# A change to a kernel

A Trainium2 kernel in raw Bass. Each change is traced through the code before it is run; then its result is given, and at the end why.

## The inputs

From the reference program:

~~~python
kernel_name = 'mk_cond_resid_d4_seqx_r4_8db887'
~~~

The reference program's inputs, by name, type and shape:

~~~text
x: float32 [4, 512, 256]
cond_8: float32 [4, 8]
L0_cond_weight: float32 [8, 256, 256]
L0_cond_mask: float32 [256, 256]
L0_cond_bias: float32 [256]
L1_cond_W_up: float32 [8, 512, 256]
L1_cond_b_up: float32 [8, 512]
L1_cond_W_gate: float32 [8, 512, 256]
L1_cond_b_gate: float32 [8, 512]
L1_cond_W_down: float32 [8, 256, 512]
L1_cond_b_down: float32 [8, 256]
L2_cond_skill_gate: float32 [8, 256, 1024]
L2_cond_skill_up: float32 [8, 256, 1024]
L2_cond_skill_down: float32 [8, 1024, 256]
L2_cond_shared_gate: float32 [256, 1024]
L2_cond_shared_up: float32 [256, 1024]
L2_cond_shared_down: float32 [1024, 256]
L3_cond_W_base: float32 [256, 256]
L3_cond_b_base: float32 [256]
L3_cond_As: float32 [8, 16, 256]
L3_cond_Bs: float32 [8, 256, 16]
~~~

## The kernel

This version passes the check below. Parts that the changes do not touch are left out, as marked.

~~~python
from contextlib import ExitStack
import numpy as np
import concourse.bass as bass
from concourse import mybir
F32 = mybir.dt.float32
F32R = mybir.dt.float32r
I32 = mybir.dt.int32
BF16 = mybir.dt.bfloat16
ALU = mybir.AluOpType
ACT = mybir.ActivationFunctionType
AX = mybir.AxisListType
P = 128
B, T, D = 4, 512, 256
E = 8
CB = D // P
H1, H2 = 512, 1024
TILES1, TILES2 = H1 // P, H2 // P
UNITS2 = 3
WT = 3 * D
DOWN0 = 2 * D
W0_PIECES = [(m, first, 2) for m in range(CB) for first in range(0, E, 2)]
PE_EXPERTS = 5
RAW = 8
SPLIT = 4
AHEAD = 2
RANK = 16
LORA_SCALE = 32.0 / RANK
MOE_SCALE = 1.0 / 12
WARMUP = 15
ROUTE_OFF = -3.0e38
C_COND, C_REP, C_B0, C_B3, C_REV, NCOLS = 0, 32, 36, 38, 40, 64
BU, BG, BD, NB1 = 0, TILES1, 2 * TILES1, 2 * TILES1 + CB
BLOCKS = [(1, 0, 0), (2, 0, 0), (2, 0, 1)]
for row in range(1, B):
    BLOCKS += [(1, row, 0), (2, row - 1, 2), (2, row, 0), (2, row, 1)]
BLOCKS += [(2, B - 1, 2)]
SIZE = [TILES1 if layer == 1 else TILES2 for layer, _, _ in BLOCKS]
FIRST = [sum(SIZE[:k]) for k in range(len(BLOCKS))]
NT = sum(SIZE)
TILES = [(n, k, i, *BLOCKS[k]) for k in range(len(BLOCKS)) for i, n in enumerate(range(FIRST[k], FIRST[k] + SIZE[k]))]
def block_at(layer, row, unit=0):
    return BLOCKS.index((layer, row, unit))
def build(nc, x_d, w0_d, mask_d, w1_d, b1_d, w2_d, base_d, lora_a_d, lora_b_d, out_d):
    ctx = ExitStack()
    with ctx:
        def sb(name, shape, dt=F32):
            return ctx.enter_context(nc.sbuf_tensor(name, shape, dt))
        def psum(name, shape):
            return ctx.enter_context(nc.psum_tensor(name, shape, F32))
        def sem(name):
            return ctx.enter_context(nc.semaphore(name))
        primed = sb("primed", [P, len(BLOCKS) + 1])
        rep_scaled = sb("rep_scaled", [P, B])
        b1 = sb("b1", [P, B, NB1])
        r_eq = sb("r_eq", [P, B, E])
        r_rank = sb("r_rank", [P, B, E])
        r_one = sb("r_one", [P, 2, B, E])
        r_cond2 = sb("r_cond2", [P, B, E])
        r_exp = sb("r_exp", [P, B, E])
# ... lines 60 to 77 left out
        act = sb("act", [P, 2, T])
        hid = sb("hid", [P, 2, T])
        hid_hi = sb("hid_hi", [P, 2, T], F32R)
        hid_lo = sb("hid_lo", [P, 2, T], F32R)
        raw = sb("raw", [P, RAW, WT])
        w_hi = sb("w_hi", [P, SPLIT, WT], F32R)
        w_lo = sb("w_lo", [P, SPLIT, WT], F32R)
        cols_w0 = sb("cols_w0", [P, NCOLS + CB * E * D])
        mask = sb("mask", [P, CB * D])
        w0_sum = sb("w0_sum", [P, CB * D])
        w0_masked = sb("w0_masked", [P, CB * D])
        w0_hi = sb("w0_hi", [P, CB * D], F32R)
        w0_lo = sb("w0_lo", [P, CB * D], F32R)
        base = sb("base", [P, CB * D])
        w3 = sb("w3", [P, B, CB * D])
        w3_hi = sb("w3_hi", [P, B, CB * D], F32R)
        w3_lo = sb("w3_lo", [P, B, CB * D], F32R)
        diag = sb("diag", [P, E, P])
        lora_bw_hi = sb("lora_bw_hi", [P, B, D], F32R)
        lora_bw_lo = sb("lora_bw_lo", [P, B, D], F32R)
        lora_a = sb("lora_a", [P, D])
        lora_a_hi = sb("lora_a_hi", [P, D], F32R)
        lora_a_lo = sb("lora_a_lo", [P, D], F32R)
        lora_b = sb("lora_b", [P, D])
        zeros = sb("zeros", [P, 2 * P], BF16)
        ident = sb("ident", [P, P])
        act_ps = psum("act_ps", [P, 2, T])
        lin_ps = psum("lin_ps", [P, 2, T])
        acc_ps = psum("acc_ps", [P, CB, T])
        aux_ps = psum("aux_ps", [P, CB, T])
        x_in = [sem(f"x_in{b}") for b in range(B)]
        w0_in = [sem(f"w0_in{q}") for q in range(len(W0_PIECES))]
        mask_in = sem("mask_in")
        b1_in = [sem(f"b1_in{b}") for b in range(B)]
        lora_b_in = sem("lora_b_in")
        lora_a_in = sem("lora_a_in")
        base_in = sem("base_in")
        raw_in = [sem(f"raw_in{s}") for s in range(RAW)]
        out_stored = sem("out_stored")
        route = sem("route")
        route_exp = sem("route_exp")
        expert_ready = sem("expert_ready")
        ident_ready = sem("ident_ready")
        zeros_ready = sem("zeros_ready")
        primed_ready = sem("primed_ready")
        diag_ready = sem("diag_ready")
        w0_row0_done = sem("w0_row0_done")
        w0_step = sem("w0_step")
        w0_part_step = sem("w0_part_step")
        x1_part_added = sem("x1_part_added")
        x1_part_hi = sem("x1_part_hi")
        w0_masked_ready = sem("w0_masked_ready")
        w0_hi_ready = sem("w0_hi_ready")
        w0_lo_ready = sem("w0_lo_ready")
        l0_done = sem("l0_done")
        l0_added = sem("l0_added")
        x_hi_ready = [sem(f"x_hi_ready{layer}") for layer in range(4)]
        x_lo_ready = [sem(f"x_lo_ready{layer}") for layer in range(4)]
        w_hi_ready = sem("w_hi_ready")
        w_hi_c0_ready = sem("w_hi_c0_ready")
        w_lo_ready = sem("w_lo_ready")
        w_lo_c0_ready = sem("w_lo_c0_ready")
        act_done = sem("act_done")
        lin_done = sem("lin_done")
        act_ready = sem("act_ready")
        hid_ready = sem("hid_ready")
        hid_hi_ready = sem("hid_hi_ready")
        hid_lo_ready = sem("hid_lo_ready")
        down_done = sem("down_done")
        half_done = sem("half_done")
        unit_added = sem("unit_added")
        rep_scaled_ready = sem("rep_scaled_ready")
        lora_bw_ready = sem("lora_bw_ready")
        lora_bw_hi_ready = sem("lora_bw_hi_ready")
        lora_bw_lo_ready = sem("lora_bw_lo_ready")
        lora_a_hi_ready = sem("lora_a_hi_ready")
        lora_a_lo_ready = sem("lora_a_lo_ready")
        lora_done = sem("lora_done")
        w3_lora_ready = sem("w3_lora_ready")
        w3_ready = sem("w3_ready")
        w3_hi_ready = sem("w3_hi_ready")
        w3_lo_ready = sem("w3_lo_ready")
        l3_done = sem("l3_done")
        l3_added = sem("l3_added")
        x_flat = x[:, :, :, :].rearrange("p b c t -> p (b c t)")
        cols = cols_w0[:, 0:NCOLS]
        w0 = cols_w0[:, NCOLS:NCOLS + CB * E * D].rearrange("p (m e d) -> p m e d", m=CB, e=E)
        def x_part(t, b, c):
            return t[:, (b * CB + c) * T:(b * CB + c + 1) * T]
        def x_row(t, b):
            return t[:, b * CB * T:(b + 1) * CB * T]
        lora_bw = w3[:, :, 0:D]
        def w0_piece(m, g):
            return [q for q, (pm, first, count) in enumerate(W0_PIECES) if pm == m and first <= g < first + count][0]
        def w0_half(t, m):
            return t[:, m * CB * P:(m + 1) * CB * P]
        def cond(b, e):
            return cols[:, C_COND + b * E + e:C_COND + b * E + e + 1]
        def lora_bank(g):
            return [aux_ps[:, 0, :], aux_ps[:, 1, :], act_ps[:, 1, :], lin_ps[:, 1, :]][g]
        def l3_bank(b, m, t):
            if b < B - 1:
                return aux_ps[:, m, :]
            return [act_ps[:, 0, :], lin_ps[:, 0, :] if t == 0 else act_ps[:, 1, :]][m]
        L3_PIECES = [(b, m, 0, T) for b in range(B) for m in range(CB)][:-1] + [
            (B - 1, CB - 1, 0, T // 2), (B - 1, CB - 1, T // 2, T // 2)]
        def load_w0(queue, q):
            m, first, count = W0_PIECES[q]
            a = NCOLS + (m * E + first) * D if q else 0
            z = NCOLS + (m * E + first + count) * D
            queue.dma_start(cols_w0[:, a:z], w0_d[:, a:z]).then_inc(w0_in[q], 16)
        block = ctx.enter_context(nc.Block())
        @block.sync
        def _(sp):
            def load_tile(n, src):
                if n >= RAW:
                    sp.wait_ge(w_hi_ready, n - (RAW - 1))
                    sp.wait_ge(w_lo_ready, n - (RAW - 1))
                sp.dma_start(raw[:, n % RAW, :], src).then_inc(raw_in[n % RAW], 16)
            def store(first, end):
                for q in range(first, end):
                    b, m, t, count = L3_PIECES[q]
                    sp.wait_ge(l3_added, q + 1)
                    sp.dma_start(out_d[b, :, m, t:t + count], x[:, b, m, t:t + count]).then_inc(out_stored, 16)
            for q in (0, 1, 2, 3, 4, 5, 7):
                load_w0(sp, q)
            sp.wait_ge(expert_ready, 1)
            for n, k, i, layer, b, u in TILES:
                if i == 0 and (layer, b, u) == (2, 0, 1):
                    sp.wait_ge(expert_ready, 2)
                if i == 0 and u < 2:
                    e = sp.value_load(expert[0:1, u * B + b:u * B + b + 1], min_val=0, max_val=E - 1)
                if u == 2:
                    load_tile(n, w2_d[E, i, :, :])
                else:
                    w_d = w1_d if layer == 1 else w2_d
                    load_tile(n, w_d[bass.ds(e, 1), i, :, :].rearrange("a p n -> (a p) n"))
                if layer == 1 and i == 2:
                    sp.dma_start(b1[:, b, :], b1_d[bass.ds(e, 1), :, :].rearrange("a p n -> (a p) n")).then_inc(b1_in[b], 16)
                if n == 3:
                    sp.dma_start(lora_b[:, :], lora_b_d).then_inc(lora_b_in, 16)
                    sp.dma_start(lora_a[:, :], lora_a_d).then_inc(lora_a_in, 16)
                if n in (5, 10, 14):
                    r = {5: 1, 10: 2, 14: 3}[n]
                    sp.dma_start(x_row(x_flat, r), x_d[r]).then_inc(x_in[r], 16)
                if n == 8:
                    sp.dma_start(base[:, :], base_d).then_inc(base_in, 16)
                if (layer, u, i) == (2, 1, 5) and b >= 1 and b < B - 1:
                    store((b - 1) * CB, b * CB)
            store((B - 2) * CB, len(L3_PIECES))
            sp.wait_ge(out_stored, 16 * len(L3_PIECES))
        @block.tensor
        def _(pe):
            def product(out, hi, lo, cols_of, mov_hi, mov_lo, first, last, done=None, before=None):
                n = len(cols_of)
                for q, c in enumerate(cols_of):
                    if before is not None:
                        before(q)
                    pe.matmul(out, hi[:, c:c + P], mov_hi[q], start=first and q == 0, stop=False)
                    pe.matmul(out, hi[:, c:c + P], mov_lo[q], start=False, stop=False)
                    mm = pe.matmul(out, lo[:, c:c + P], mov_hi[q], start=False, stop=last and q == n - 1)
                if done is not None:
                    mm.then_inc(done, 1)
            def x_block(layer, b):
                def wait(c):
                    pe.wait_ge(x_hi_ready[layer], b * CB + c + 1)
                    pe.wait_ge(x_lo_ready[layer], b * CB + c + 1)
                return wait
            def up_block(n, c, xh, xl):
                hi, lo = w_hi[:, n % SPLIT, :], w_lo[:, n % SPLIT, :]
                if n == 0 and c == 0:
                    pe.wait_ge(w_hi_c0_ready, 1)
                else:
                    pe.wait_ge(w_hi_ready, n + 1)
                if c == 0:
                    if n >= 2:
                        pe.wait_ge(act_ready, n - 1)
                if n < 2 and c == 0:
                    pe.wait_ge(w_lo_c0_ready, n + 1)
                else:
                    pe.wait_ge(w_lo_ready, n + 1)
                product(act_ps[:, n % 2, :], hi, lo, [c * P], xh[c:c + 1], xl[c:c + 1], c == 0, c == CB - 1,
                        act_done if c == CB - 1 else None)
                if c == 0 and n >= 2:
                    pe.wait_ge(hid_ready, n - 1)
                product(lin_ps[:, n % 2, :], hi, lo, [D + c * P], xh[c:c + 1], xl[c:c + 1], c == 0, c == CB - 1,
                        lin_done if c == CB - 1 else None)
            def up(n, xh, xl, before=None):
                hi, lo = w_hi[:, n % SPLIT, :], w_lo[:, n % SPLIT, :]
                pe.wait_ge(w_hi_ready, n + 1)
                pe.wait_ge(w_lo_ready, n + 1)
                pe.wait_ge(act_ready, n - 1)
                if n == TILES1 + 1:
                    pe.wait_ge(w3_lora_ready, 3)
                product(act_ps[:, n % 2, :], hi, lo, [c * P for c in range(CB)], xh, xl, True, True, act_done, before)
                pe.wait_ge(hid_ready, n - 1)
                if n == TILES1 + 1:
                    pe.wait_ge(w3_lora_ready, B)
                product(lin_ps[:, n % 2, :], hi, lo, [D + c * P for c in range(CB)], xh, xl, True, True, lin_done)
            def down(n):
                _, k, i, _, _, _ = TILES[n]
                pe.wait_ge(hid_lo_ready, n + 1)
                hi, lo = w_hi[:, n % SPLIT, :], w_lo[:, n % SPLIT, :]
                split_end = n in (TILES1 - 1, NT - 1)
                for m in range(CB):
                    if n == 0:
                        pe.wait_ge(w0_masked_ready, m + 1)
                    if i == 0 and k >= 1:
                        pe.wait_ge(unit_added, (k - 1) * CB + m + 1)
# ... lines 287 to 289 left out
            def x_parts(b, hi=x_hi, lo=x_lo):
                return [x_part(hi, b, c) for c in range(CB)], [x_part(lo, b, c) for c in range(CB)]
            def sum_row0(m):
                experts = PE_EXPERTS if m == 0 else E
                for g in range(experts):
                    if g == W0_PIECES[w0_piece(m, g)][1]:
                        pe.wait_ge(w0_in[w0_piece(m, g)], 16)
                    pe.wait_ge(diag_ready, g + 1)
                    mm = pe.matmul(acc_ps[:, m, 0:D], diag[:, g, :], w0[:, m, g, :], start=g == 0,
                                   stop=g == experts - 1)
                mm.then_inc(w0_row0_done, 1)
            def layer0(b, m):
                xh, xl = x_parts(b % 2, x0_hi, x0_lo)
                if b == 1:
                    pe.wait_ge(w3_lora_ready, m + 1)
                if b >= 1:
                    pe.wait_ge(l0_added, (b - 1) * CB + m + 1)
                if b >= 2:
                    pe.wait_ge(l3_added, (b - 2) * CB + m + 1)
                pe.wait_ge(w0_hi_ready, b * CB + m + 1)
                pe.wait_ge(w0_lo_ready, b * CB + m + 1)
                product(aux_ps[:, m, :], w0_hi[:, :], w0_lo[:, :], [(m * CB + c) * P for c in range(CB)],
                        xh, xl, True, True, l0_done, x_block(0, b) if m == 0 else None)
# ... lines 313 to 328 left out
            def layer3(b, m):
                pe.wait_ge(w3_hi_ready, b + 1)
                pe.wait_ge(w3_lo_ready, b + 1)
                if b < B - 1:
                    pe.wait_ge(l0_added, (b + 2) * CB)
                xh, xl = x_parts(b)
                for _, _, t, count in [piece for piece in L3_PIECES if piece[:2] == (b, m)]:
                    product(l3_bank(b, m, t)[:, t:t + count], w3_hi[:, b, :], w3_lo[:, b, :],
                            [c * D + m * P for c in range(CB)], [v[:, t:t + count] for v in xh],
                            [v[:, t:t + count] for v in xl], True, True, l3_done, x_block(3, b) if m == 0 else None)
            def layer3_block(b, m, c):
                pe.wait_ge(w3_hi_ready, b + 1)
                pe.wait_ge(w3_lo_ready, b + 1)
                pe.wait_ge(l0_added, B * CB)
                x_block(3, b)(c)
                product(l3_bank(b, m, 0), w3_hi[:, b, :], w3_lo[:, b, :], [c * D + m * P], [x_part(x_hi, b, c)],
                        [x_part(x_lo, b, c)], c == 0, c == CB - 1, l3_done if c == CB - 1 else None)
            pe.wait_ge(zeros_ready, 1)
            for _ in range(WARMUP):
                pe.matmul(aux_ps[:, 1, 0:2 * P], zeros[:, 0:P], zeros[:, :], start=True, stop=True)
            sum_row0(0)
# ... lines 350 to 356 left out
            for n, k, i, layer, b, u in TILES[2:]:
# ... lines 358 to 363 left out
                else:
                    up(n, *x_parts(b), x_block(layer, b) if i == 0 else None)
                    if n < TILES1:
                        down(n - 2)
                    elif n < NT - 2:
                        down(n - 1)
                    elif n == NT - 1:
                        down(n - 2)
                        down(n - 1)
# ... lines 373 to 390 left out
            layer3(B - 1, 1)
        @block.scalar
        def _(act_e):
            def split_weights(n):
                act_e.wait_ge(raw_in[n % RAW], 16 * (n // RAW + 1))
                if n >= SPLIT:
                    act_e.wait_ge(down_done, n - (SPLIT - 1))
                act_e.activation(w_hi[:, n % SPLIT, :], raw[:, n % RAW, :], ACT.Copy).then_inc(w_hi_ready, 1)
            def split_weights0(part):
                if part == 0:
                    act_e.wait_ge(raw_in[0], 16)
                a, z = part * WT // 2, (part + 1) * WT // 2
                act_e.activation(w_hi[:, 0, a:z], raw[:, 0, a:z],
                                 ACT.Copy).then_inc(w_hi_c0_ready if part == 0 else w_hi_ready, 1)
            def activate(n, func, bias):
                act_e.wait_ge(act_done, n + 1)
                if n >= 2:
                    act_e.wait_ge(hid_ready, n - 1)
                act_e.activation(act[:, n % 2, :], act_ps[:, n % 2, :], func, bias=bias).then_inc(act_ready, 1)
            def split_hidden(n):
                act_e.wait_ge(hid_ready, n + 1)
                if n >= 2:
                    act_e.wait_ge(down_done, n - 1)
                act_e.activation(hid_hi[:, n % 2, :], hid[:, n % 2, :], ACT.Copy).then_inc(hid_hi_ready, 1)
            def split_w0(b, m):
                act_e.wait_ge(w0_masked_ready, b * CB + m + 1)
                if b >= 1:
                    act_e.wait_ge(l0_done, b * CB)
                act_e.activation(w0_half(w0_hi[:, :], m), w0_half(w0_masked[:, :], m), ACT.Copy).then_inc(w0_hi_ready, 1)
            def split_x0(b):
                act_e.wait_ge(x_in[b], 16)
                if b >= 2:
                    act_e.wait_ge(l0_done, (b - 1) * CB)
                for c in range(CB):
                    act_e.activation(x_part(x0_hi, b % 2, c), x_part(x_flat, b, c), ACT.Copy).then_inc(x_hi_ready[0], 1)
            def split_x(layer, b, c):
                if layer == 1:
                    act_e.wait_ge(l0_added, b * CB + c + 1)
                else:
                    act_e.wait_ge(unit_added, (block_at(1, b) if layer == 2 else block_at(2, b, 2)) * CB + c + 1)
                act_e.activation(x_part(x_hi, b, c), x_part(x_flat, b, c), ACT.Copy).then_inc(x_hi_ready[layer], 1)
            def split_x1(half):
                if half == 0:
                    act_e.wait_ge(x1_part_added, 1)
                else:
                    act_e.wait_ge(l0_added, 1)
                act_e.activation(x_part(x_hi, 0, 0)[:, half * T // 2:(half + 1) * T // 2],
                                 x[:, 0, 0, half * T // 2:(half + 1) * T // 2],
                                 ACT.Copy).then_inc(x1_part_hi if half == 0 else x_hi_ready[1], 1)
            def split_lora_bw(pair):
                act_e.wait_ge(lora_bw_ready, 2 * pair + 2)
                act_e.activation(lora_bw_hi[:, 2 * pair:2 * pair + 2, :], lora_bw[:, 2 * pair:2 * pair + 2, :],
                                 ACT.Copy).then_inc(lora_bw_hi_ready, 1)
            def copy_lora(g):
                pair, c = g // 2, g % 2
                act_e.wait_ge(lora_done, g + 1)
                act_e.activation(w3[:, 2 * pair:2 * pair + 2, c * D:(c + 1) * D],
                                 lora_bank(g).rearrange("p (b d) -> p b d", b=2), ACT.Copy).then_inc(w3_lora_ready, 1)
            def split_w3(b):
                act_e.wait_ge(w3_ready, b + 1)
                act_e.activation(w3_hi[:, b, :], w3[:, b, :], ACT.Copy).then_inc(w3_hi_ready, 1)
            def func_of(k):
                return ACT.Silu if BLOCKS[k][0] == 1 else ACT.Gelu_apprx_tanh
            def prime(k):
                act_e.activation(primed[:, k:k + 1], zeros[:, k:k + 1], func_of(k)).then_inc(primed_ready, 1)
            def diagonals():
                act_e.wait_ge(ident_ready, 1)
                act_e.wait_ge(w0_in[0], 16)
                for g in range(E):
                    act_e.activation(diag[:, g, :], ident[:, :], ACT.Copy, scale=cond(0, g)).then_inc(diag_ready, 1)
            act_e.wait_ge(zeros_ready, 1)
            act_e.activation(primed[:, len(BLOCKS):], zeros[:, 0:1], ACT.Exp).then_inc(primed_ready, 1)
            act_e.dma_start(mask[:, :], mask_d).then_inc(mask_in, 16)
            act_e.dma_start(x_row(x_flat, 0), x_d[0]).then_inc(x_in[0], 16)
            load_w0(act_e, 6)
            diagonals()
            act_e.wait_ge(route, 2)
            act_e.activation(r_exp[:, :, :], r_prob[:, :, :], ACT.Exp).then_inc(route_exp, 1)
            prime(0)
            split_x0(0)
            split_w0(0, 0)
            split_weights0(0)
            split_w0(0, 1)
            split_weights0(1)
            split_x1(0)
            split_x1(1)
            split_weights(1)
            split_x(1, 0, 1)
            split_weights(2)
            for n, k, i, layer, b, u in TILES:
                if layer == 1 and i == 0:
                    act_e.wait_ge(b1_in[b], 16)
                activate(n, func_of(k), b1[:, b, BU + i:BU + i + 1] if layer == 1 else 0.0)
                if n == 0:
                    split_weights(n + 3)
                if TILES1 <= n < NT - AHEAD:
                    split_weights(n + AHEAD)
                if k == 1 and i == SIZE[1] - 1:
                    split_w0(1, 0)
                    split_w0(1, 1)
                if k >= 2 and i == 1 and BLOCKS[k - 1][0] == 1:
                    split_x(2, BLOCKS[k - 1][1], 0)
                if k >= 2 and i == 1 and BLOCKS[k - 1][0] == 2 and BLOCKS[k - 1][2] == 2:
                    split_x(3, BLOCKS[k - 1][1], 0)
                if k == 2 and i == 4:
                    split_x(1, 1, 0)
                if (layer, u, i) == (2, 1, 3) and 1 <= b < B - 1:
                    split_x(1, b + 1, 0)
                if (layer, b, u, i) == (2, 0, 2, 7) or (layer, u, i) == (2, 0, 6) and b >= 1:
                    split_w3(b)
                if (layer, u, i) == (2, 2, 4) and b < B - 2:
                    split_w0(b + 2, 0)
                    split_w0(b + 2, 1)
                split_hidden(n)
                if n in (0, 1):
                    split_lora_bw(n)
                if n == 1:
                    act_e.wait_ge(lora_a_in, 16)
                    act_e.activation(lora_a_hi[:, :], lora_a[:, :], ACT.Copy).then_inc(lora_a_hi_ready, 1)
                if n == TILES1 - 2:
                    split_weights(n + AHEAD)
                if n == TILES1 - 1:
                    prime(1)
                    split_weights(n + AHEAD)
                    split_x(2, 0, 0)
                    split_x(2, 0, 1)
# ... lines 517 to 535 left out
        def _(dve):
            step = [0]
            def routed(ins):
                step[0] += 1
                ins.then_inc(route, 1)
                dve.wait_ge(route, step[0])
            c8 = cols[:, C_COND:C_COND + B * E].rearrange("p (b e) -> p b e", b=B)
            rev = cols[:, C_REV:C_REV + E].rearrange("p (a e) -> p a e", a=1).to_broadcast([P, B, E])
            def each(t):
                return t.rearrange("p (b a) -> p b a", a=1).to_broadcast([P, B, E])
            def pick(q, values):
                if q:
                    routed(dve.tensor_reduce(r_max[:, q, :], values, AX.X, ALU.max))
                routed(dve.tensor_tensor(r_eq[:, :, :], values, each(r_max[:, q, :]), ALU.is_ge))
                routed(dve.tensor_tensor(r_rank[:, :, :], r_eq[:, :, :], rev, ALU.mult))
                routed(dve.tensor_reduce(r_pick[:, q, :], r_rank[:, :, :], AX.X, ALU.max))
                routed(dve.tensor_tensor(r_one[:, q, :, :], rev, each(r_pick[:, q, :]), ALU.is_equal))
            def chosen(q):
                routed(dve.tensor_scalar(expert_f[:, q, :], r_pick[:, q, :], -1.0, float(E), ALU.mult, ALU.add))
                dve.tensor_copy(expert[:, q * B:(q + 1) * B], expert_f[:, q, :]).then_inc(expert_ready, 1)
            def routing_first():
                dve.wait_ge(w0_in[0], 16)
                routed(dve.tensor_reduce(r_max[:, 0, :], c8, AX.X, ALU.max))
                routed(dve.tensor_tensor(r_prob[:, :, :], c8, each(r_max[:, 0, :]), ALU.subtract))
                pick(0, c8)
                chosen(0)
            def routing_second():
                routed(dve.scalar_tensor_tensor(out=r_cond2[:, :, :].rearrange("p b e -> p (b e)"),
                                                in0=r_one[:, 0, :, :].rearrange("p b e -> p (b e)"), scalar=ROUTE_OFF,
                                                in1=cols[:, C_COND:C_COND + B * E], op0=ALU.mult, op1=ALU.add))
                pick(1, r_cond2[:, :, :])
                chosen(1)
            def routing_softmax():
                dve.wait_ge(route_exp, 1)
                routed(dve.tensor_reduce(r_sum[:, :], r_exp[:, :, :], AX.X, ALU.add))
                routed(dve.reciprocal(r_inv[:, :], r_sum[:, :]))
                routed(dve.tensor_tensor(r_prob[:, :, :], r_exp[:, :, :], each(r_inv[:, :]), ALU.mult))
                for q in range(2):
                    routed(dve.tensor_tensor(r_rank[:, :, :], r_prob[:, :, :], r_one[:, q, :, :], ALU.mult))
                    routed(dve.tensor_reduce(r_two[:, q, :], r_rank[:, :, :], AX.X, ALU.add))
            def routing_total():
                routed(dve.memset(unit_w[:, :, :], 1.0))
                routed(dve.tensor_tensor(r_tot[:, :], r_two[:, 0, :], r_two[:, 1, :], ALU.add))
                routed(dve.reciprocal(r_inv[:, :], r_tot[:, :]))
            def routing_weight(q):
                routed(dve.tensor_tensor(r_w[:, :, q], r_two[:, q, :], r_inv[:, :], ALU.mult))
                routed(dve.tensor_scalar(r_w12[:, :, q], r_w[:, :, q], MOE_SCALE, None, ALU.mult))
                routed(dve.scalar_tensor_tensor(out=unit_w[:, :, q], in0=r_w[:, :, q], scalar=1.0 - MOE_SCALE,
                                                in1=r_w12[:, :, q], op0=ALU.mult, op1=ALU.add))
            def halves(t):
                return t.rearrange("p (m d) -> p m d", m=CB)
            def sum_w0(b, g):
# ... lines 588 to 592 left out
                if g == 0:
                    if b >= 2:
                        dve.wait_ge(w0_masked_ready, b * CB)
                    ins = dve.tensor_scalar(halves(w0_sum[:, :]), w0[:, :, g, :], cond(b, g), None, ALU.mult)
                else:
                    dve.wait_ge(w0_step, (b - 1) * E + g)
                    ins = dve.scalar_tensor_tensor(out=halves(w0_sum[:, :]), in0=w0[:, :, g, :], scalar=cond(b, g),
                                                   in1=halves(w0_sum[:, :]), op0=ALU.mult, op1=ALU.add)
                ins.then_inc(w0_step, 1)
            def part_row0():
                part = w0_half(w0_sum[:, :], 0)
                for q, g in enumerate(range(PE_EXPERTS, E)):
                    dve.wait_ge(w0_in[w0_piece(0, g)], 16)
                    if q == 0:
                        ins = dve.tensor_scalar(part, w0[:, 0, g, :], cond(0, g), None, ALU.mult)
                    else:
                        dve.wait_ge(w0_part_step, q)
                        ins = dve.scalar_tensor_tensor(out=part, in0=w0[:, 0, g, :], scalar=cond(0, g), in1=part,
                                                       op0=ALU.mult, op1=ALU.add)
                    ins.then_inc(w0_part_step, 1)
                dve.wait_ge(w0_part_step, E - PE_EXPERTS)
                dve.wait_ge(w0_row0_done, 1)
                dve.tensor_tensor(part, acc_ps[:, 0, 0:D], part, ALU.add).then_inc(w0_part_step, 1)
            def mask_row0(m):
                if m == 0:
                    dve.wait_ge(mask_in, 16)
                    dve.wait_ge(w0_part_step, E - PE_EXPERTS + 1)
                    total = w0_half(w0_sum[:, :], 0)
                else:
                    dve.wait_ge(w0_row0_done, m + 1)
                    total = acc_ps[:, m, 0:D]
                dve.tensor_tensor(w0_half(w0_masked[:, :], m), total, w0_half(mask[:, :], m),
                                  ALU.mult).then_inc(w0_masked_ready, 1)
            def mask_w0(b):
                dve.wait_ge(w0_step, b * E)
                for m in range(CB):
                    dve.tensor_tensor(w0_half(w0_masked[:, :], m), w0_half(w0_sum[:, :], m), w0_half(mask[:, :], m),
                                      ALU.mult).then_inc(w0_masked_ready, 1)
            def split_w0(b, m):
                dve.wait_ge(w0_hi_ready, b * CB + m + 1)
                dve.tensor_tensor(w0_half(w0_lo[:, :], m), w0_half(w0_masked[:, :], m),
                                  w0_half(w0_hi[:, :].bitcast(F32), m), ALU.subtract).then_inc(w0_lo_ready, 1)
            def split_x0(b, c):
                dve.wait_ge(x_hi_ready[0], b * CB + c + 1)
                dve.tensor_tensor(x_part(x0_lo, b % 2, c), x_part(x_flat, b, c),
                                  x_part(x0_hi, b % 2, c).bitcast(F32), ALU.subtract).then_inc(x_lo_ready[0], 1)
            def split_x(layer, b, c):
                dve.wait_ge(x_hi_ready[layer], b * CB + c + 1)
                dve.tensor_tensor(x_part(x_lo, b, c), x_part(x_flat, b, c), x_part(x_hi, b, c).bitcast(F32),
                                  ALU.subtract).then_inc(x_lo_ready[layer], 1)
            def split_weights(n, part, parts=2):
                a, z = part * WT // parts, (part + 1) * WT // parts
                if n == 0 and part == 0:
                    dve.wait_ge(w_hi_c0_ready, 1)
                else:
                    dve.wait_ge(w_hi_ready, n + 1)
                ins = dve.tensor_tensor(w_lo[:, n % SPLIT, a:z], raw[:, n % RAW, a:z],
                                        w_hi[:, n % SPLIT, a:z].bitcast(F32), ALU.subtract)
                if part == parts - 1:
                    ins.then_inc(w_lo_ready, 1)
                elif n < 2:
                    ins.then_inc(w_lo_c0_ready, 1)
            def hidden(n, bias):
                dve.wait_ge(act_ready, n + 1)
                dve.wait_ge(lin_done, n + 1)
                if bias is None:
                    ins = dve.tensor_tensor(hid[:, n % 2, :], lin_ps[:, n % 2, :], act[:, n % 2, :], ALU.mult)
                else:
                    ins = dve.scalar_tensor_tensor(out=hid[:, n % 2, :], in0=lin_ps[:, n % 2, :], scalar=bias,
                                                   in1=act[:, n % 2, :], op0=ALU.add, op1=ALU.mult)
                ins.then_inc(hid_ready, 1)
            def split_hidden(n):
                dve.wait_ge(hid_hi_ready, n + 1)
                dve.tensor_tensor(hid_lo[:, n % 2, :], hid[:, n % 2, :], hid_hi[:, n % 2, :].bitcast(F32),
                                  ALU.subtract).then_inc(hid_lo_ready, 1)
            def add_l0(b, m):
                dve.wait_ge(l0_done, b * CB + m + 1)
                dve.scalar_tensor_tensor(out=x[:, b, m, :], in0=aux_ps[:, m, :],
                                         scalar=cols[:, C_B0 + m:C_B0 + m + 1], in1=x[:, b, m, :],
                                         op0=ALU.add, op1=ALU.add).then_inc(l0_added, 1)
            def add_x1(half):
                if half == 0:
                    dve.wait_ge(l0_done, 1)
                t, z = half * T // 2, (half + 1) * T // 2
                dve.scalar_tensor_tensor(out=x[:, 0, 0, t:z], in0=aux_ps[:, 0, t:z], scalar=cols[:, C_B0:C_B0 + 1],
                                         in1=x[:, 0, 0, t:z], op0=ALU.add,
                                         op1=ALU.add).then_inc(x1_part_added if half == 0 else l0_added, 1)
            def split_x1(half):
                dve.wait_ge(x1_part_hi if half == 0 else x_hi_ready[1], 1)
                t, z = half * T // 2, (half + 1) * T // 2
                ins = dve.tensor_tensor(x_part(x_lo, 0, 0)[:, t:z], x[:, 0, 0, t:z],
                                        x_part(x_hi, 0, 0)[:, t:z].bitcast(F32), ALU.subtract)
                if half == 1:
                    ins.then_inc(x_lo_ready[1], 1)
            def add_block(k):
                layer, b, u = BLOCKS[k]
                if 0 < k < len(BLOCKS) - 1:
                    dve.wait_ge(down_done, FIRST[k] + SIZE[k])
                if layer == 1:
                    for m in range(CB):
                        if k == 0:
                            dve.wait_ge(*((half_done, 1) if m == 0 else (down_done, SIZE[0])))
                        dve.scalar_tensor_tensor(out=x[:, b, m, :], in0=acc_ps[:, m, :],
                                                 scalar=b1[:, b, BD + m:BD + m + 1], in1=x[:, b, m, :],
                                                 op0=ALU.add, op1=ALU.add).then_inc(unit_added, 1)
                elif k < len(BLOCKS) - 1:
                    dve.scalar_tensor_tensor(out=x_row(x_flat, b), in0=acc_ps[:, :, :].rearrange("p c t -> p (c t)"),
                                             scalar=unit_w[:, b, u:u + 1], in1=x_row(x_flat, b),
                                             op0=ALU.mult, op1=ALU.add).then_inc(unit_added, CB)
                else:
# ... lines 703 to 706 left out
            def add_base(b):
                if b == 0:
                    dve.wait_ge(base_in, 16)
                dve.wait_ge(w3_lora_ready, b + 1)
                dve.tensor_tensor(w3[:, b, :], w3[:, b, :], base[:, :], ALU.add).then_inc(w3_ready, 1)
            def split_w3(b):
                dve.wait_ge(w3_hi_ready, b + 1)
                dve.tensor_tensor(w3_lo[:, b, :], w3[:, b, :], w3_hi[:, b, :].bitcast(F32),
                                  ALU.subtract).then_inc(w3_lo_ready, 1)
            def add_l3(first, end):
                for q in range(first, end):
                    b, m, t, count = L3_PIECES[q]
                    dve.wait_ge(l3_done, q + 1)
                    dve.scalar_tensor_tensor(out=x[:, b, m, t:t + count], in0=l3_bank(b, m, t)[:, t:t + count],
                                             scalar=cols[:, C_B3 + m:C_B3 + m + 1], in1=x[:, b, m, t:t + count],
                                             op0=ALU.add, op1=ALU.add).then_inc(l3_added, 1)
            def between(n, k, i, layer, b, u):
                def both(f, *args):
                    for c in range(CB):
                        f(*args, c)
                if n == TILES1 - 1:
                    add_block(0)
                    both(split_x, 2, 0)
                    split_weights(n + AHEAD, 0, 1)
                if k == 1:
                    if i == 0:
# ... lines 733 to 750 left out
                    if i == 7:
                        both(split_w0, 1)
                        routing_weight(1)
                if k == 2:
# ... lines 755 to 766 left out
                if k >= 2 and i == 1 and BLOCKS[k - 1][0] == 1:
                    both(split_x, 2, BLOCKS[k - 1][1])
                if k >= 2 and i == 1 and BLOCKS[k - 1][0] == 2 and BLOCKS[k - 1][2] == 2:
                    both(split_x, 3, BLOCKS[k - 1][1])
                if (layer, b, u) == (2, 1, 0) and i in (2, 4, 7):
                    sum_w0(3, (2, 4, 7).index(i))
                if (layer, b, u) == (2, 1, 1) and i in (0, 1, 3, 5, 6):
                    sum_w0(3, 3 + (0, 1, 3, 5, 6).index(i))
                if (layer, u, i) == (2, 2, 3) and b < B - 2:
                    mask_w0(b + 2)
                if (layer, u, i) == (2, 2, 4) and b < B - 2:
                    both(split_w0, b + 2)
                if (layer, u, i) == (2, 2, 5) and b < B - 2:
                    both(split_x0, b + 2)
                if (layer, u, i) == (2, 1, 2) and 1 <= b < B - 1:
                    both(add_l0, b + 1)
                if (layer, u, i) == (2, 1, 4) and 1 <= b < B - 1:
                    both(split_x, 1, b + 1)
                if (layer, u, i) == (2, 0, 3) and 1 <= b < B - 1:
                    add_l3((b - 1) * CB, b * CB)
                if (layer, b, u, i) == (2, 0, 2, 6) or (layer, u, i) == (2, 0, 5) and b >= 1:
                    add_base(b)
                if (layer, b, u, i) == (2, 0, 2, 7) or (layer, u, i) == (2, 0, 6) and b >= 1:
                    split_w3(b)
            dve.memset(zeros[:, :], 0.0).then_inc(zeros_ready, 1)
            routing_first()
            dve.tensor_scalar(rep_scaled[:, :], cols[:, C_REP:C_REP + B], LORA_SCALE, None,
                              ALU.mult).then_inc(rep_scaled_ready, 1)
            part_row0()
            mask_row0(0)
            split_x0(0, 0)
            split_x0(0, 1)
            split_w0(0, 0)
            mask_row0(1)
            split_weights(0, 0)
            split_w0(0, 1)
            add_x1(0)
            add_x1(1)
            split_x1(0)
            split_x1(1)
            add_l0(0, 1)
            split_weights(1, 0)
            split_x(1, 0, 1)
            split_weights(0, 1)
            split_weights(1, 1)
            split_weights(2, 0, 1)
            for n, k, i, layer, b, u in TILES:
                if layer == 1 and i == 0:
                    dve.wait_ge(b1_in[b], 16)
                hidden(n, b1[:, b, BG + i:BG + i + 1] if layer == 1 else None)
                ahead = n + 3 if n == 0 else n + AHEAD
                if (n == 0 or n >= TILES1) and ahead < NT:
                    split_weights(ahead, 0)
                if i == 0 and k >= 2:
                    add_block(k - 1)
                split_hidden(n)
                if (n == 0 or n >= TILES1) and ahead < NT:
                    split_weights(ahead, 1)
                if n == TILES1 - 2:
                    split_weights(ahead, 0, 1)
                between(n, k, i, layer, b, u)
            add_block(len(BLOCKS) - 1)
            for c in range(CB):
                split_x(3, B - 1, c)
            add_l3((B - 2) * CB, len(L3_PIECES))
        @block.gpsimd
        def _(pool):
            pool.wait_ge(zeros_ready, 1)
            pool.affine_select(out=ident[:, :], in_=zeros[:, 0:P], pattern=[[1, P]], compare_op=ALU.not_equal, fill=1.0,
                               base=0, channel_multiplier=-1).then_inc(ident_ready, 1)
            pool.wait_ge(rep_scaled_ready, 1)
            pool.wait_ge(lora_b_in, 16)
            for b in range(B):
                pool.tensor_scalar(lora_bw[:, b, :], lora_b[:, :], rep_scaled[:, b:b + 1], None,
                                   ALU.mult).then_inc(lora_bw_ready, 1)
            for b in range(B):
                pool.wait_ge(lora_bw_ready, b + 1)
                pool.wait_ge(lora_bw_hi_ready, b // 2 + 1)
                pool.tensor_tensor(lora_bw_lo[:, b, :], lora_bw[:, b, :], lora_bw_hi[:, b, :].bitcast(F32),
                                   ALU.subtract).then_inc(lora_bw_lo_ready, 1)
            pool.wait_ge(lora_a_hi_ready, 1)
            pool.tensor_tensor(lora_a_lo[:, :], lora_a[:, :], lora_a_hi[:, :].bitcast(F32),
                               ALU.subtract).then_inc(lora_a_lo_ready, 1)
def kernel(x, cond_8, L0_cond_weight, L0_cond_mask, L0_cond_bias, L1_cond_W_up, L1_cond_b_up, L1_cond_W_gate,
           L1_cond_b_gate, L1_cond_W_down, L1_cond_b_down, L2_cond_skill_gate, L2_cond_skill_up, L2_cond_skill_down,
           L2_cond_shared_gate, L2_cond_shared_up, L2_cond_shared_down, L3_cond_W_base, L3_cond_b_base, L3_cond_As,
           L3_cond_Bs):
    import concourse.bacc as bacc
    from concourse.bass_utils import run_bass_kernel_spmd
    def arr(a):
        return np.asarray(a)
    def in_blocks(a):
        a = np.swapaxes(arr(a), -1, -2)
        a = a.reshape(*a.shape[:-2], CB, P, a.shape[-1])
        return np.swapaxes(a, -3, -2)
    def tiles(a, lin, down):
        n, _, h = a.shape
        both = [w.reshape(n, CB, P, h // P, P).transpose(0, 3, 2, 1, 4).reshape(n, h // P, P, D) for w in (a, lin)]
        return np.concatenate([*both, down.reshape(n, h // P, P, D)], axis=-1)
    def by_half(a):
        a = a.reshape(*a.shape[:-1], CB, P)
        return np.swapaxes(a, -3, -2).reshape(*a.shape[:-3], CB * D)
    def swap(a):
        return np.swapaxes(arr(a), -1, -2)
    def with_shared(skill, shared):
        return np.concatenate([arr(skill), arr(shared)[None]], axis=0)
# ... lines 873 to 881 left out
    arrays = {
        "x_in": arr(x).reshape(B, T, CB, P).transpose(0, 3, 2, 1),
        "w0_in": np.concatenate([cols, by_half(in_blocks(L0_cond_weight)).reshape(E, P, CB, D).transpose(
            1, 2, 0, 3).reshape(P, CB * E * D)], axis=1),
        "mask_in": by_half(in_blocks(L0_cond_mask)),
        "w1_in": tiles(swap(L1_cond_W_up), swap(L1_cond_W_gate), swap(L1_cond_W_down)),
        "b1_in": b1,
# ... lines 889 to 897 left out
    args = [nc.dram_tensor(name, a.shape, F32, kind="ExternalInput").ap() for name, a in arrays.items()]
    out = nc.dram_tensor("out", (B, P, CB, T), F32, kind="ExternalOutput").ap()
# ... lines 900 to 903 left out
~~~

## The check

Each version is built for the chip and then run in the instruction-level simulator with its race detector on. The run must end, and the outputs must be finite and agree with the reference within bounds. A version can fail by a data race, a semaphore race, a deadlock, NaN or inf, wrong values, a read of memory that it has not written, or a refusal by the build. The simulator fills memory that was never written with NaN and refuses most reads of bytes that still belong to an earlier tile. The race detector takes semaphore waits and drains, with what follows from them, as order. Queue order serves between TensorE's matmuls and transposes, except in the row-tile case below; on another engine it does not order a compute instruction's write after an earlier compute instruction's read, whatever the distance. It also counts as data races, when nothing orders them, two engines on one PSUM bank and 32-partition quadrant, reads included; two matmuls from different row tiles of one tiling mode into one bank and quadrant; and two Pool instructions in which different Q7 cores both read or both write the same 16 partitions, the cores being counted from each operand's start partition. A wait on an engine's compute instruction covers its earlier compute instructions. Most reads of SBUF or PSUM bytes last written under another tensor's name are refused, padding included.

## Change 1, to the kernel above

~~~diff
--- before.py
+++ after.py
@@ -18,7 +18,7 @@
 UNITS2 = 3
 WT = 3 * D
 DOWN0 = 2 * D
-W0_PIECES = [(m, first, 2) for m in range(CB) for first in range(0, E, 2)]
+W0_PIECES = [(m, first, 2) for m in range(CB) for first in range(0, E, 2)][:-1] + [(1, 6, 1), (1, 7, 1)]
 PE_EXPERTS = 5
 RAW = 8
 SPLIT = 4
@@ -26,7 +26,7 @@
 RANK = 16
 LORA_SCALE = 32.0 / RANK
 MOE_SCALE = 1.0 / 12
-WARMUP = 15
+WARMUP = 16
 ROUTE_OFF = -3.0e38
 C_COND, C_REP, C_B0, C_B3, C_REV, NCOLS = 0, 32, 36, 38, 40, 64
 BU, BG, BD, NB1 = 0, TILES1, 2 * TILES1, 2 * TILES1 + CB
@@ -105,6 +105,7 @@
         lin_ps = psum("lin_ps", [P, 2, T])
         acc_ps = psum("acc_ps", [P, CB, T])
         aux_ps = psum("aux_ps", [P, CB, T])
+        x0_in = [sem(f"x0_in{c}") for c in range(CB)]
         x_in = [sem(f"x_in{b}") for b in range(B)]
         w0_in = [sem(f"w0_in{q}") for q in range(len(W0_PIECES))]
         mask_in = sem("mask_in")
@@ -136,7 +137,7 @@
         w_hi_ready = sem("w_hi_ready")
         w_hi_c0_ready = sem("w_hi_c0_ready")
         w_lo_ready = sem("w_lo_ready")
-        w_lo_c0_ready = sem("w_lo_c0_ready")
+        w_lo_c0_ready = [sem(f"w_lo_c0_ready{n}") for n in range(2)]
         act_done = sem("act_done")
         lin_done = sem("lin_done")
         act_ready = sem("act_ready")
@@ -199,7 +200,7 @@
                     b, m, t, count = L3_PIECES[q]
                     sp.wait_ge(l3_added, q + 1)
                     sp.dma_start(out_d[b, :, m, t:t + count], x[:, b, m, t:t + count]).then_inc(out_stored, 16)
-            for q in (0, 1, 2, 3, 4, 5, 7):
+            for q in (0, 2, 4, 5, 6, 7, 8):
                 load_w0(sp, q)
             sp.wait_ge(expert_ready, 1)
             for n, k, i, layer, b, u in TILES:
@@ -253,7 +254,7 @@
                     if n >= 2:
                         pe.wait_ge(act_ready, n - 1)
                 if n < 2 and c == 0:
-                    pe.wait_ge(w_lo_c0_ready, n + 1)
+                    pe.wait_ge(w_lo_c0_ready[n], 1)
                 else:
                     pe.wait_ge(w_lo_ready, n + 1)
                 product(act_ps[:, n % 2, :], hi, lo, [c * P], xh[c:c + 1], xl[c:c + 1], c == 0, c == CB - 1,
@@ -418,10 +419,13 @@
                     act_e.wait_ge(l0_done, b * CB)
                 act_e.activation(w0_half(w0_hi[:, :], m), w0_half(w0_masked[:, :], m), ACT.Copy).then_inc(w0_hi_ready, 1)
             def split_x0(b):
-                act_e.wait_ge(x_in[b], 16)
+                if b >= 1:
+                    act_e.wait_ge(x_in[b], 16)
                 if b >= 2:
                     act_e.wait_ge(l0_done, (b - 1) * CB)
                 for c in range(CB):
+                    if b == 0:
+                        act_e.wait_ge(x0_in[c], 16)
                     act_e.activation(x_part(x0_hi, b % 2, c), x_part(x_flat, b, c), ACT.Copy).then_inc(x_hi_ready[0], 1)
             def split_x(layer, b, c):
                 if layer == 1:
@@ -458,24 +462,26 @@
                 act_e.wait_ge(w0_in[0], 16)
                 for g in range(E):
                     act_e.activation(diag[:, g, :], ident[:, :], ACT.Copy, scale=cond(0, g)).then_inc(diag_ready, 1)
+            load_w0(act_e, 1)
+            load_w0(act_e, 3)
+            act_e.dma_start(mask[:, :], mask_d).then_inc(mask_in, 16)
+            for c in range(CB):
+                act_e.dma_start(x_part(x_flat, 0, c), x_d[0, :, c, :]).then_inc(x0_in[c], 16)
             act_e.wait_ge(zeros_ready, 1)
             act_e.activation(primed[:, len(BLOCKS):], zeros[:, 0:1], ACT.Exp).then_inc(primed_ready, 1)
-            act_e.dma_start(mask[:, :], mask_d).then_inc(mask_in, 16)
-            act_e.dma_start(x_row(x_flat, 0), x_d[0]).then_inc(x_in[0], 16)
-            load_w0(act_e, 6)
             diagonals()
             act_e.wait_ge(route, 2)
             act_e.activation(r_exp[:, :, :], r_prob[:, :, :], ACT.Exp).then_inc(route_exp, 1)
             prime(0)
+            split_w0(0, 0)
             split_x0(0)
-            split_w0(0, 0)
+            split_w0(0, 1)
             split_weights0(0)
-            split_w0(0, 1)
-            split_weights0(1)
             split_x1(0)
             split_x1(1)
             split_weights(1)
             split_x(1, 0, 1)
+            split_weights0(1)
             split_weights(2)
             for n, k, i, layer, b, u in TILES:
                 if layer == 1 and i == 0:
@@ -642,16 +648,13 @@
                                   ALU.subtract).then_inc(x_lo_ready[layer], 1)
             def split_weights(n, part, parts=2):
                 a, z = part * WT // parts, (part + 1) * WT // parts
-                if n == 0 and part == 0:
-                    dve.wait_ge(w_hi_c0_ready, 1)
-                else:
-                    dve.wait_ge(w_hi_ready, n + 1)
+                dve.wait_ge(w_hi_ready, n + 1)
                 ins = dve.tensor_tensor(w_lo[:, n % SPLIT, a:z], raw[:, n % RAW, a:z],
                                         w_hi[:, n % SPLIT, a:z].bitcast(F32), ALU.subtract)
                 if part == parts - 1:
                     ins.then_inc(w_lo_ready, 1)
-                elif n < 2:
-                    ins.then_inc(w_lo_c0_ready, 1)
+                elif n == 1:
+                    ins.then_inc(w_lo_c0_ready[1], 1)
             def hidden(n, bias):
                 dve.wait_ge(act_ready, n + 1)
                 dve.wait_ge(lin_done, n + 1)
@@ -794,11 +797,10 @@
                               ALU.mult).then_inc(rep_scaled_ready, 1)
             part_row0()
             mask_row0(0)
+            split_w0(0, 0)
             split_x0(0, 0)
             split_x0(0, 1)
-            split_w0(0, 0)
             mask_row0(1)
-            split_weights(0, 0)
             split_w0(0, 1)
             add_x1(0)
             add_x1(1)
@@ -834,6 +836,10 @@
             pool.wait_ge(zeros_ready, 1)
             pool.affine_select(out=ident[:, :], in_=zeros[:, 0:P], pattern=[[1, P]], compare_op=ALU.not_equal, fill=1.0,
                                base=0, channel_multiplier=-1).then_inc(ident_ready, 1)
+            pool.wait_ge(w_hi_c0_ready, 1)
+            for a, z in ((0, D), (D, D + P)):
+                ins = pool.tensor_tensor(w_lo[:, 0, a:z], raw[:, 0, a:z], w_hi[:, 0, a:z].bitcast(F32), ALU.subtract)
+            ins.then_inc(w_lo_c0_ready[0], 1)
             pool.wait_ge(rep_scaled_ready, 1)
             pool.wait_ge(lora_b_in, 16)
             for b in range(B):
~~~

### Trace

1. The diff, hunk by hunk.
- `W0_PIECES`: the last m=1 pair becomes two single-expert pieces, 9 in all; `w0_in` grows to 9.
- `WARMUP` goes from 15 to 16; these matmuls write `aux_ps` bank 1.
- New `x0_in[0..1]`; `w_lo_c0_ready` becomes a list of two.
- SP loads pieces 0, 2, 4, 5, 6, 7, 8.
- PE `up_block` waits on `w_lo_c0_ready[n]` at 1.
- ACT `split_x0(0)` waits on `x0_in[c]`.
- ACT prologue: pieces 1 and 3, the mask and two halves of x row 0 are issued first; `split_w0(0, 0)` precedes `split_x0(0)`; `split_w0(0, 1)` precedes `split_weights0(0)`; `split_weights0(1)` moves behind `split_weights(1)` and `split_x(1, 0, 1)`.
- DVE `split_weights` always waits on `w_hi_ready`; its call `(0, 0)` is removed; `split_w0(0, 0)` moves up.
- Pool makes `w_lo[:, 0, 0:384]` from `raw[:, 0, :]` and `w_hi[:, 0, :]`.

2. Pieces: q=0..3 are m=0 at 0, 2, 4, 6; q=4..6 are m=1 at 0, 2, 4; q=7 is (1,6,1) and q=8 is (1,7,1). SP has seven and ACT has 1 and 3, so each is loaded once. Piece 8 ends at column NCOLS + 16*D, the end of the tensor. `sum_row0(1)` waits at g = 0, 2, 4, 6, 7, since g=7 is now the first of its own piece. `part_row0` takes g=5, 6, 7 from pieces 2 and 3. The waits in `sum_w0` are partly left out. DVE has already waited for `w0_row0_done` at 2 in `mask_row0(1)`, behind PE's waits on every m=1 piece, so that closes even without them.

3. Row 0 of x: `x_d[0, :, c, :]` is [P, T], matching `x_part(x_flat, 0, c)`. Each half has its own semaphore reaching 16. DVE `split_x0(0, c)` waits for `x_hi_ready[0]` at c+1, behind ACT's wait for that half. `add_x1` reads half 0 after DVE's earlier wait. No printed line waits on `x_in[0]`, as `split_x0` now uses it for b >= 1 only.

4. Can the new prologue lock? ACT does `split_w0(0, 0)` on masked 1, then x0 halves, then `split_w0(0, 1)` on masked 2. DVE does `mask_row0(0)`, `split_w0(0, 0)`, two x0 splits, then `mask_row0(1)`; each wait meets an earlier ACT instruction. Next ACT does `split_weights0(0)`, two `split_x1`, `split_weights(1)`, and `split_x(1, 0, 1)` on `l0_added` 2. DVE gives `l0_added` 2 in `add_l0(0, 1)`, before `split_weights(1, 0)` waits for `w_hi_ready` 2. No cycle appears in the printed lines. Pool waits only for `w_hi_c0_ready`, which ACT raises before needing any later Pool result.

5. `w_hi_ready` now means something else: the first increment comes from tile 1 and the second from tile 0's second half. `up_block(0, 1)` waits for `w_hi_ready` at 1 and reads columns 384:512, which `split_weights0(1)` writes. Is that a race? It also waits for `w_lo_ready` at 1, raised by DVE `split_weights(0, 1)`. That follows DVE `split_weights(1, 0)`, which waited for `w_hi_ready` at 2. So PE inherits both ACT writes. The suspicion closes. DVE's own read for part 1 is covered by the same earlier wait at 2.

6. The Pool product: it reads columns 0:256 and 256:384 after `w_hi_c0_ready`, and ACT's first half is 0:384. ACT had waited for `raw_in[0]` at 16, so raw has landed. All three operands are in SBUF, which Pool may access, and the same form serves `lora_bw_lo`. Both instructions use the same partitions per core and neither reads the other's output. PE's c=0 takes lo 0:128 and 256:384, written under the `w_lo_c0_ready[0]` wait; c=1 takes 128:256 from Pool and 384:512 from DVE. The data reach PE correctly.

7. When is `raw[:, 0, :]` overwritten? SP's `load_tile(8, ...)` writes slot 8 % 8 = 0. Its waits are `sp.wait_ge(w_hi_ready, 1)` and `sp.wait_ge(w_lo_ready, 1)`. Before this change DVE read both halves of raw slot 0, so `w_lo_ready` 1 covered both. Now the first 384 columns are read by Pool, which raises only `w_lo_c0_ready[0]`. Does `w_lo_ready` 1 carry Pool's read?
The DVE instruction that raises it waits on `w_hi_ready`. Earlier DVE waits are `x_hi_ready[1]`, `x1_part_hi`, `l0_done` up to 2, `w0_hi_ready`, `w0_row0_done`, `mask_in` and routing. ACT's side comes through waits such as `l0_added`, `raw_in` and `ident_ready`; the last is a Pool instruction before the product and does not cover it. Nobody in the printed code waits for `w_lo_c0_ready[0]` except PE's `up_block(0, 0)`.

8. Could `l0_done` 2 carry PE's wait back to DVE? Only if `layer0(0, 1)` stood after `up_block(0, 0)`. Lines 350 to 356, which hold those calls, are left out. `up_block(0, 0)` needs layer 1 input, which needs `l0_done` 1, `add_x1` and the x1 splits. `layer0(0, 1)` needs only w0's second half, which DVE and ACT make before `add_x1`. The printed engine orders therefore suit both layer 0 calls before the up blocks, and that gives no edge from Pool. This placement is an inference.

9. Does SP gain the edge otherwise before tile 8? Tiles 0 to 7 have no slot waits. SP waits only for `expert_ready` 1, a DVE routing increment far earlier. The b1, lora, and x row 1 transfers add no waits. The later Pool semaphore `lora_bw_ready` is awaited by ACT in the main loop at n=0, after `w_hi_ready` 2, so it does not reach the needed values. Thus the DMA write into `raw[:, 0, 0:384]` and Pool's reads have no order. In time, Pool would usually finish first, but between these two the detector takes only waits and drains, with what follows from them, as order. For tile 16, `w_hi_ready` 9 follows PE results and Pool is covered.

10. Reuse of `w_lo` slot 0: DVE writes for tile 4 after `w_hi_ready` 5, behind ACT's `down_done` 1, behind PE's wait on Pool. Closed. `raw` slot 1 for tile 9 waits for `w_lo_ready` 2, and DVE reads both halves of tile 1. `w_hi_ready` 2 covers both ACT reads of slots 0 and 1. For slot 0, ACT's second-half read is covered through `w_lo_ready` 1.

11. Weighing: pieces, x row 0, the swapped `w_hi_ready` increments and the queue orders all hold. The one open access is Pool's read of raw slot 0 against the DMA of tile 8. The forecast is a data race there, with the hidden placement of `layer0(0, 1)` as the remaining doubt.

Verdict before the run: it fails with a data race (chance of passing: 17 in 100).

### Result

The version failed with a data race.

~~~text
RaceCondition: Single-core race (core 0)
WRITE(raw) without proper synchronization with prior op READ(raw) which is Pool instruction #7, but this WRITE is only synchronized with Pool instructions through #6. The current op is SDMA packets on HWDGE queue of SP (qSPDynamicHW) engines 0,1,2,3,4,5,6,7,8,9,10,11,12,13,14,15 (#19 on engine 0).
Prior Instruction I-6280 :  PL TensorTensor wait:S[w_hi_c0_ready]>=1 out=[dt.float32r@w_lo_set:[[3072, 128], [1, 256]]] in=[dt.float32@raw_set:[[6144, 128], [1, 256]], dt.float32@w_hi_set:[[3072, 128], [1, 256]]] op=AluOpType.subtract 
Current Instruction I-132 :  SP DMACopy out=[dt.float32@raw_set:[[6144, 128], [1, 768]], R64[SP_bcreg0_lo:SP_bcreg0_hi]] in=[dt.float32@w2_in_set:R[SP_tmp_130][[768, 128], [1, 768]], R64[SP_bcreg0_lo:SP_bcreg0_hi]] queue=qSPDynamicHW mode=Copy oob_is_err=True cce_op=AluOpType.bypass single_packet=False ant_dge_precooked=True  update:S[raw_in0]+=16
~~~

## Trying a fix

Steps 7 and 9 found this fault. Pool #7, the `tensor_tensor` over columns 0:256, reads `raw` slot 0, and SP's `w2` load with `update:S[raw_in0]+=16` overwrites it. The wait here counts `w_lo_c0_ready[0]`, which Pool's second product raises, covering both reads.

~~~diff
--- before.py
+++ after.py
@@ -195,4 +195,6 @@
                     sp.wait_ge(w_hi_ready, n - (RAW - 1))
                     sp.wait_ge(w_lo_ready, n - (RAW - 1))
+                if n == RAW:
+                    sp.wait_ge(w_lo_c0_ready[0], 1)
                 sp.dma_start(raw[:, n % RAW, :], src).then_inc(raw_in[n % RAW], 16)
             def store(first, end):
~~~

SP now issues tile 8 only after both Pool reads of slot 0, and its later loads inherit that order. Pool needs only `zeros_ready` and `w_hi_c0_ready`, which ACT raises from tile 0, so the wait closes no cycle. The semaphore has a single increment, awaited at 1 by PE and SP. Other printed slot reuses are covered. The remaining risk is a second fault in the left-out lines that this race hid. Chance of passing: 90 in 100.

The patched version passed the check.

The pass confirms that SP's new wait at tile 8 closes the race and hides no second fault that the check finds; the patched version was not run on a chip. The patch cures the fault with only the order needed and takes back no line of change 1. It gives up only SP's freedom to issue tile 8 and later loads before Pool's second product. By the code, a DVE wait for `w_lo_c0_ready[0]` before `w_lo_ready` is first raised would also serve.

## Why change 1 failed

The deciding rule comes from the code and the message: when a reader moves to another engine, the wait that releases its buffer has to follow that reader too. Before the change DVE read both halves of slot 0 before raising `w_lo_ready`, so SP's wait at 1 covered them. A chip has the same gap, because the Trainium skill ("Trainium Architecture — The Big Picture") says that engines synchronise only through semaphores. Late Pool reads could take tile 8's bytes (not run).

The trace in hindsight. The forecast was right, by the reported cause. Step 7 decided it, and step 9 closed SP's other routes.

Step 4: "Pool waits only for `w_hi_c0_ready`" is false; `pool.wait_ge(zeros_ready, 1)` stands earlier. In the same step "each wait meets an earlier ACT instruction" is false of `mask_row0(1)`, which waits for PE's `w0_row0_done` at 2; this makes no cycle, since the `diag_ready` that PE needs there comes from earlier ACT instructions. Step 7: "Earlier DVE waits are" gives a list that leaves out `w0_in`, `x_hi_ready[0]`, `w0_part_step` and `w_hi_ready` at 2. None of these follows Pool's product.

Step 8 inferred the place of `layer0(0, 1)` from left-out lines; the result settles that no route through PE reached SP. That slot 0 was the only fault in change 1 that the check finds is supported by the pass of the patched version.

To carry over. When part of an operand's reading moves to another engine, follow the buffer's release semaphores back and check that the wait before the next write into the buffer, by a DMA or an engine, also covers the new reader.
